# A change to a kernel

A Trainium2 kernel in Tile for eight cores. Each change is traced through the code before it is run; then its result is given, and at the end why.

## The inputs

From the reference program:

~~~python
kernel_name = 'mk_seq_preln_d1_jaxref_r2_288565'
~~~

The reference program's inputs, by name, type and shape, before any split over the cores:

~~~text
L0_attn_x: bfloat16 [4, 2048, 512]
L0_attn_ln_g: bfloat16 [512]
L0_attn_ln_b: bfloat16 [512]
L0_attn_W_qkv: bfloat16 [512, 1536]
L0_attn_b_qkv: bfloat16 [1536]
L0_attn_W_gate: bfloat16 [512, 512]
L0_attn_b_gate: bfloat16 [512]
L0_attn_W_proj: bfloat16 [512, 512]
L0_attn_b_proj: bfloat16 [512]
L0_ffn_U1: bfloat16 [512, 128]
L0_ffn_V1: bfloat16 [128, 2048]
L0_ffn_b1: bfloat16 [2048]
L0_ffn_U2: bfloat16 [2048, 128]
L0_ffn_V2: bfloat16 [128, 512]
L0_ffn_b2: bfloat16 [512]
~~~

## The kernel

This version passes the check below.

~~~python
from concourse import bass, mybir
from concourse.libnrt import (
    PhysicalAddress,
    get_dma_mask_from_physical,
    logical_to_physical_core_id,
)
from concourse.masks import make_identity
ACT = mybir.ActivationFunctionType
ALU = mybir.AluOpType
BF = mybir.dt.bfloat16
F32 = mybir.dt.float32
EPS = 1e-5
P = 128
D = 512
KT = 4
TOK = 1024
NCH = TOK // P
NH = 16
DFF = 2048
FT = DFF // P
def input_shard_spec():
    return {"L0_attn_x": (("core_a", "core_b"), "hbm", None)}
def _route(arm, rank):
    base = arm.logical - arm.logical % 8
    src = arm.pa.phys
    dst = logical_to_physical_core_id(base + rank, arm.node_id_4, trn_type="TRN2")
    pa = PhysicalAddress.from_phys(dst)
    return pa.pnc, pa.rid, get_dma_mask_from_physical(src, dst)
def _bits(x):
    return bin(x).count("1")
def kernel(tc, ins, outs):
    nc = tc.nc
    x = ins["L0_attn_x"].rearrange("b t d -> (b t) d")
    out = outs[0].rearrange("b t d -> (b t) d")
    MT = 256
    NM = TOK // MT
    CM = MT // P
    from contextlib import ExitStack
    with ExitStack() as es:
        cst = es.enter_context(tc.sbuf_pool(name="cst", bufs=1))
        wrk = es.enter_context(tc.sbuf_pool(name="wrk", bufs=2))
        ps2 = es.enter_context(tc.psum_pool(name="ps2", bufs=2))
        ps1 = es.enter_context(tc.psum_pool(name="ps1", bufs=4))
        sinit = cst.tile([P, 4, 33], F32, name="sinit")
        recv = [cst.tile([P, 7, CM, D], BF, name=f"recv{m}") for m in range(NM)]
        nc.gpsimd.memset(sinit[:], 0.0)
        cc = es.enter_context(
            tc.collective(
                replica_groups=[list(range(8))],
                shared_outs=[sinit[:]] + [r[:] for r in recv],
                sems=1 + NM,
            )
        )
        xt = cst.tile([P, NCH, D], BF, name="xt", tag="H1")
        xv = x.rearrange("(c p) d -> p c d", p=P)
        for c in range(0, NCH, 2):
            nc.sync.dma_start(out=xt[:, c : c + 2, :], in_=xv[:, c : c + 2, :])
        rows = cst.tile([40, P], BF, name="rows")
        r0 = 0
        for nm in ("L0_attn_b_qkv", "L0_attn_b_gate", "L0_attn_ln_g", "L0_attn_ln_b", "L0_ffn_b1"):
            n = ins[nm].shape[0] // P
            nc.scalar.dma_start(out=rows[r0 : r0 + n, :], in_=ins[nm].rearrange("(n p) -> n p", p=P))
            r0 += n
        wqkv = ins["L0_attn_W_qkv"].rearrange("(k p) n -> p k n", p=P)
        def wload(name, src, eng, n=D, k=KT):
            t = cst.tile([P, k, n], BF, name=name)
            eng.dma_start(out=t[:], in_=src)
            return t
        wg = wload("wg", ins["L0_attn_W_gate"].rearrange("(k p) n -> p k n", p=P), nc.scalar)
        wk = wload("wk", wqkv[:, :, D : 2 * D], nc.sync)
        wv = wload("wv", wqkv[:, :, 2 * D : 3 * D], nc.scalar)
        def bcast(name, src, eng):
            t = cst.tile([P, D], BF, name=name)
            eng.dma_start(out=t[:], in_=src.partition_broadcast(P))
            return t
        bv = bcast("bv", ins["L0_attn_b_qkv"][2 * D : 3 * D], nc.scalar)
        bproj = bcast("bproj", ins["L0_attn_b_proj"][:], nc.scalar)
        b2 = bcast("b2", ins["L0_ffn_b2"][:], nc.scalar)
        wq = wload("wq", wqkv[:, :, 0:D], nc.sync)
        wp = wload("wp", ins["L0_attn_W_proj"].rearrange("(k p) n -> p k n", p=P), nc.sync)
        u1 = wload("u1", ins["L0_ffn_U1"].rearrange("(k p) n -> p k n", p=P), nc.sync, n=P)
        v1 = cst.tile([P, DFF], BF, name="v1")
        nc.sync.dma_start(out=v1[:], in_=ins["L0_ffn_V1"][:])
        u2 = wload("u2", ins["L0_ffn_U2"].rearrange("(k p) n -> p k n", p=P), nc.sync, n=P, k=FT)
        v2 = cst.tile([P, D], BF, name="v2")
        nc.sync.dma_start(out=v2[:], in_=ins["L0_ffn_V2"][:])
        ident = cst.tile([P, P], BF, name="ident")
        make_identity(nc, ident[:])
        mask = cst.tile([P, P], BF, name="mask")
        nc.gpsimd.memset(mask[:], 1.0)
        nc.gpsimd.affine_select(
            out=mask[:], in_=mask[:], pattern=[[1, P]], compare_op=ALU.is_ge, fill=0.0,
            base=0, channel_multiplier=-1,
        )
        ones = cst.tile([P, P], BF, name="ones")
        nc.gpsimd.memset(ones[:], 1.0)
        mhalf = cst.tile([P, 16], F32, name="mhalf")
        nc.gpsimd.memset(mhalf[:], -0.5)
        bias = cst.tile([P, 40], F32, name="bias")
        bps = ps1.tile([P, 512], BF, name="bps", tag="n")
        nc.tensor.transpose(bps[:, 0:40], rows[:], ident[0:40, 0:40])
        nc.vector.tensor_copy(bias[:], bps[:, 0:40])
        bq_c, bk_c, bg_c, lg_c, lb_c, b1_c = 0, 4, 12, 16, 20, 24
        y1 = cst.tile([P, NCH, D], BF, name="y1", tag="A")
        idr = cst.tile([P, NCH, 2, P], BF, name="idr", tag="I")
        mv = cst.tile([P, NCH, 2], F32, name="mv")
        HB = 4
        y1T = cst.tile([P, KT, TOK], BF, name="y1T", tag="B")
        y2T = cst.tile([P, KT, TOK], BF, name="y2T", tag="C")
        for h in range(NCH // HB):
            cs = slice(h * HB, (h + 1) * HB)
            for c in range(h * HB, (h + 1) * HB):
                st = wrk.tile([P, 6], F32, name="st", tag="st")
                nc.vector.bn_stats(st[:], xt[:, c, :])
                nc.vector.bn_aggr(mv[:, c, :], st[:])
            arg = wrk.tile([P, 2, HB], F32, name="arg", tag="arg")
            pw = wrk.tile([P, 2, HB], F32, name="pw", tag="pw")
            var = mv[:, cs, 1]
            nc.vector.tensor_scalar(arg[:, 0, :], var, EPS, None, op0=ALU.add)
            nc.vector.scalar_tensor_tensor(arg[:, 1, :], arg[:, 0, :], EPS, var, op0=ALU.mult, op1=ALU.add)
            nc.gpsimd.tensor_tensor(
                pw[:].rearrange("p a b -> p (a b)"), arg[:].rearrange("p a b -> p (a b)"),
                mhalf[:, 0 : 2 * HB], op=ALU.pow,
            )
            r2 = wrk.tile([P, HB], F32, name="r2", tag="r2")
            nc.vector.tensor_tensor(r2[:], pw[:, 0, :], arg[:, 0, :], op=ALU.mult)
            nc.vector.tensor_tensor(r2[:], r2[:], pw[:, 1, :], op=ALU.mult)
            for j in range(HB):
                c = h * HB + j
                nc.vector.tensor_scalar(
                    y1[:, c, :], xt[:, c, :], mv[:, c, 0:1], pw[:, 0, j : j + 1],
                    op0=ALU.subtract, op1=ALU.mult,
                )
                nc.vector.tensor_copy(idr[:, c, 0, :], ident[:])
                nc.vector.tensor_scalar(idr[:, c, 1, :], ident[:], r2[:, j : j + 1], None, op0=ALU.mult)
            for kt in range(KT):
                tp = ps2.tile([P, HB, 2, P], F32, name="tp", tag="w")
                for j in range(HB):
                    c = h * HB + j
                    nc.tensor.matmul(
                        tp[:, j].rearrange("p a b -> p (a b)"),
                        lhsT=y1[:, c, kt * P : (kt + 1) * P],
                        rhs=idr[:, c].rearrange("p a b -> p (a b)"),
                        start=True, stop=True,
                    )
                ts = slice(h * HB * P, (h + 1) * HB * P)
                nc.scalar.copy(y1T[:, kt, ts].rearrange("p (j t) -> p j t", j=HB), tp[:, :, 0, :])
                nc.vector.tensor_scalar(
                    y2T[:, kt, ts].rearrange("p (j t) -> p j t", j=HB), tp[:, :, 1, :],
                    bias[:, lg_c + kt : lg_c + kt + 1], bias[:, lb_c + kt : lb_c + kt + 1],
                    op0=ALU.mult, op1=ALU.add,
                )
        gate = cst.tile([P, KT, TOK], BF, name="gate", tag="H0")
        NW = 2
        W = TOK // NW
        rec = cst.tile([P, NCH], F32, name="rec")
        rr = cst.tile([P, TOK], BF, name="rr")
        drec = cst.tile([P, NCH, P], BF, name="drec", tag="I")
        def proj_T(w, m, wi, src):
            ps = ps1.tile([P, W], F32, name="pj", tag="n")
            for kt in range(KT):
                nc.tensor.matmul(
                    ps[:], lhsT=w[:, kt, m * P : (m + 1) * P], rhs=src[:, kt, wi * W : (wi + 1) * W],
                    start=(kt == 0), stop=(kt == KT - 1),
                )
            return ps
        for wi in range(NW):
            for m in range(KT):
                ps = proj_T(wg, m, wi, y1T)
                nc.scalar.activation(
                    gate[:, m, wi * W : (wi + 1) * W], ps[:], ACT.Sigmoid,
                    bias=bias[:, bg_c + m : bg_c + m + 1],
                )
            mps = ps1.tile([P, 512], F32, name="mps", tag="n")
            nchw = W // P
            for j in range(nchw):
                c = wi * nchw + j
                for kt in range(KT):
                    nc.tensor.matmul(
                        mps[:, j : j + 1], lhsT=gate[:, kt, c * P : (c + 1) * P], rhs=ones[:, 0:1],
                        start=(j == 0 and kt == 0), stop=(j == nchw - 1 and kt == KT - 1), skip_group_check=True,
                    )
            cw = slice(wi * nchw, (wi + 1) * nchw)
            gm = wrk.tile([P, nchw], F32, name="gm", tag="gm")
            nc.vector.tensor_scalar(gm[:], mps[:, 0:nchw], 1.0 / D, EPS, op0=ALU.mult, op1=ALU.add)
            nc.vector.reciprocal(rec[:, cw], gm[:])
            rps = ps1.tile([P, 512], F32, name="rps", tag="n")
            for j in range(nchw):
                c = wi * nchw + j
                nc.vector.tensor_scalar(drec[:, c, :], ident[:], rec[:, c : c + 1], None, op0=ALU.mult)
                nc.tensor.matmul(rps[:, j * P : (j + 1) * P], lhsT=ones[:], rhs=drec[:, c, :], start=True, stop=True)
            nc.vector.tensor_copy(rr[:, wi * W : (wi + 1) * W], rps[:])
            for m in range(KT):
                sl = gate[:, m, wi * W : (wi + 1) * W]
                nc.vector.tensor_tensor(sl, sl, rr[:, wi * W : (wi + 1) * W], op=ALU.mult)
        kT = cst.tile([P, KT, TOK], BF, name="kT")
        qT = cst.tile([P, KT, TOK], BF, name="qT", tag="B")
        def qk(dst, w, bcol, m, wi):
            ps = proj_T(w, m, wi, y2T)
            sl = slice(wi * W, (wi + 1) * W)
            u = wrk.tile([P, W], BF, name="u", tag="u", bufs=3)
            nc.scalar.activation(u[:], ps[:], ACT.Relu, bias=bias[:, bcol + m : bcol + m + 1])
            nc.vector.tensor_tensor(u[:], u[:], gate[:, m, sl], op=ALU.mult)
            nc.vector.tensor_tensor(u[:], u[:], u[:], op=ALU.mult)
            nc.gpsimd.tensor_scalar(dst[:, m, sl], u[:], 1.0, EPS, op0=ALU.mult, op1=ALU.add)
        va = cst.tile([P, NCH, NH, 33], BF, name="va")
        nc.gpsimd.memset(va[:, :, :, 32:33], 1.0)
        ktok = cst.tile([P, NCH, D], BF, name="ktok", tag="A")
        kvs = cst.tile([P, NCH, 4, 33], F32, name="kvs")
        for wi in range(NW):
            for m in range(KT):
                qk(kT, wk, bk_c, m, wi)
            for c in range(wi * (W // P), (wi + 1) * (W // P)):
                ps = ps1.tile([P, 512], F32, name="vps", tag="n")
                for kt in range(KT):
                    nc.tensor.matmul(
                        ps[:], lhsT=y2T[:, kt, c * P : (c + 1) * P], rhs=wv[:, kt, :],
                        start=(kt == 0), stop=(kt == KT - 1),
                    )
                nc.vector.tensor_tensor(
                    va[:, c, :, 0:32], ps[:].rearrange("p (h e) -> p h e", e=32),
                    bv[:].rearrange("p (h e) -> p h e", e=32), op=ALU.add,
                )
                kps = ps1.tile([P, 512], BF, name="kps", tag="n")
                for g in range(4):
                    nc.tensor.transpose(kps[:, g * P : (g + 1) * P], kT[:, g, c * P : (c + 1) * P], ident[:])
                nc.scalar.copy(ktok[:, c, :], kps[:])
                kv = ps1.tile([P, 4, 33], F32, name="kv", tag="n")
                for g in range(4):
                    for i in range(4):
                        h = 4 * g + i
                        nc.tensor.matmul(
                            kv[32 * i : 32 * i + 32, g, :], lhsT=ktok[:, c, h * 32 : h * 32 + 32], rhs=va[:, c, h, :],
                            start=(g == 0), stop=(g == 3), skip_group_check=True,
                        )
                if c == 0:
                    nc.vector.tensor_copy(kvs[:, 0], kv[:])
                else:
                    nc.vector.tensor_tensor(kvs[:, c], kvs[:, c - 1], kv[:], op=ALU.add)
        for arm in tc.SwitchCoreId([mybir.EngineType.Pool], n=256):
            rank = arm.logical % 8
            if rank % 2 == 0:
                pid, rid, msk = _route(arm, rank + 1)
                cc.remote_dma(
                    sinit[:].rearrange("p a b -> p (a b)"), kvs[:, NCH - 1].rearrange("p a b -> p (a b)"),
                    remote_sem=cc.sems[0], pid=pid, routing_id=rid, dma_engine_mask=msk,
                )
            else:
                me = logical_to_physical_core_id(arm.logical - 1, arm.node_id_4, trn_type="TRN2")
                cc.wait_inc(cc.sems[0], _bits(get_dma_mask_from_physical(me, arm.pa.phys)), acquire=[sinit[:]])
        for wi in range(NW):
            for m in range(KT):
                qk(qT, wq, bq_c, m, wi)
        stt = cst.tile([P, NCH, 4, 33], BF, name="stt")
        nc.vector.tensor_copy(stt[:, 0], sinit[:])
        for c in range(1, NCH):
            nc.vector.tensor_tensor(stt[:, c], kvs[:, c - 1], sinit[:], op=ALU.add)
        xb = cst.tile([P, NCH, D], F32, name="xb")
        for c in range(NCH):
            nc.gpsimd.tensor_tensor(xb[:, c, :], xt[:, c, :], bproj[:], op=ALU.add)
        x1 = xb
        res = cst.tile([P, NM, CM, D], BF, name="res", tag="C")
        for mac in range(NM):
            oT = wrk.tile([P, KT, MT], BF, name="oT", tag="oT")
            mv2 = wrk.tile([P, CM, 2], F32, name="mv2", tag="mv2")
            for cj in range(CM):
                c = mac * CM + cj
                tsl = slice(c * P, (c + 1) * P)
                o = wrk.tile([P, D], BF, name="o", tag="o")
                ov = o[:].rearrange("p (g i d) -> p i g d", i=4, d=32)
                for ip in range(2):
                    O = ps2.tile([P, 2, 512], F32, name="O", tag="w")
                    scs = []
                    for par in range(2):
                        i = 2 * ip + par
                        rs = slice(32 * i, 32 * i + 32)
                        sp = ps1.tile([P, 4, P], F32, name="sp", tag="n")
                        for g in range(4):
                            nc.tensor.matmul(sp[:, g, :], lhsT=kT[rs, g, tsl], rhs=qT[rs, g, tsl], start=True, stop=True)
                        sc = wrk.tile([P, 4, P], BF, name="sc", tag="sc", bufs=4)
                        if par == 0:
                            nc.vector.tensor_tensor(
                                sc[:], sp[:], mask[:].unsqueeze(1).to_broadcast([P, 4, P]), op=ALU.mult
                            )
                        else:
                            nc.scalar.copy(sc[:], sp[:])
                            nc.gpsimd.affine_select(
                                out=sc[:], in_=sc[:], pattern=[[0, 4], [1, P]], compare_op=ALU.is_ge,
                                fill=0.0, base=0, channel_multiplier=-1,
                            )
                        scs.append(sc)
                    for par in range(2):
                        i = 2 * ip + par
                        rs = slice(32 * i, 32 * i + 32)
                        for g in range(4):
                            nc.tensor.matmul(
                                O[:, par, g * 33 : (g + 1) * 33], lhsT=qT[rs, g, tsl], rhs=stt[rs, c, g, :],
                                start=(g == 0), stop=False, skip_group_check=True,
                            )
                    for par in range(2):
                        i = 2 * ip + par
                        for g in range(4):
                            nc.tensor.matmul(
                                O[:, par, g * 33 : (g + 1) * 33], lhsT=scs[par][:, g, :], rhs=va[:, c, 4 * g + i, :],
                                start=False, stop=(g == 3), skip_group_check=True,
                            )
                    Ov = O[:, :, 0:132].rearrange("p a (g e) -> p a g e", e=33)
                    den = wrk.tile([P, 2, 4], F32, name="den", tag="den")
                    nc.vector.tensor_scalar(den[:], Ov[:, :, :, 32], EPS, None, op0=ALU.add)
                    nc.vector.reciprocal(den[:], den[:])
                    nc.vector.tensor_tensor(
                        ov[:, 2 * ip : 2 * ip + 2], Ov[:, :, :, 0:32],
                        den[:].unsqueeze(3).to_broadcast([P, 2, 4, 32]), op=ALU.mult,
                    )
                ops = ps1.tile([P, 512], BF, name="ops", tag="n")
                for g in range(4):
                    nc.tensor.transpose(ops[:, g * P : (g + 1) * P], o[:, g * P : (g + 1) * P], ident[:])
                nc.scalar.copy(oT[:, :, cj * P : (cj + 1) * P], ops[:].rearrange("p (g t) -> p g t", g=4))
                pp = ps1.tile([P, 512], F32, name="pp", tag="n")
                for kt in range(KT):
                    nc.tensor.matmul(
                        pp[:], lhsT=oT[:, kt, cj * P : (cj + 1) * P], rhs=wp[:, kt, :],
                        start=(kt == 0), stop=(kt == KT - 1),
                    )
                nc.vector.tensor_tensor(x1[:, c, :], pp[:], xb[:, c, :], op=ALU.add)
                st = wrk.tile([P, 6], F32, name="st2", tag="st")
                nc.vector.bn_stats(st[:], x1[:, c, :])
                nc.vector.bn_aggr(mv2[:, cj, :], st[:])
            ve = wrk.tile([P, CM], F32, name="ve", tag="ve")
            nc.vector.tensor_scalar(ve[:], mv2[:, :, 1], EPS, None, op0=ALU.add)
            nc.gpsimd.tensor_tensor(ve[:], ve[:], mhalf[:, 0:CM], op=ALU.pow)
            yT = wrk.tile([P, KT, MT], BF, name="yT", tag="yT")
            for cj in range(CM):
                c = mac * CM + cj
                y = wrk.tile([P, D], BF, name="y", tag="y")
                nc.vector.tensor_scalar(
                    y[:], x1[:, c, :], mv2[:, cj, 0:1], ve[:, cj : cj + 1], op0=ALU.subtract, op1=ALU.mult
                )
                nc.gpsimd.tensor_tensor(x1[:, c, :], x1[:, c, :], b2[:], op=ALU.add)
                yps = ps1.tile([P, 512], BF, name="yps", tag="n")
                for g in range(4):
                    nc.tensor.transpose(yps[:, g * P : (g + 1) * P], y[:, g * P : (g + 1) * P], ident[:])
                nc.vector.tensor_copy(yT[:, :, cj * P : (cj + 1) * P], yps[:].rearrange("p (g t) -> p g t", g=4))
            Pp = ps1.tile([P, MT], F32, name="Pp", tag="n")
            for kt in range(KT):
                nc.tensor.matmul(Pp[:], lhsT=u1[:, kt, :], rhs=yT[:, kt, :], start=(kt == 0), stop=(kt == KT - 1))
            PT = wrk.tile([P, MT], BF, name="PT", tag="PT")
            nc.vector.tensor_copy(PT[:], Pp[:])
            H = cst.tile([P, FT, MT], BF, name="H", tag=f"H{mac % 2}")
            Qp = ps1.tile([P, MT], F32, name="Qp", tag="n")
            for f in range(FT):
                hp = ps1.tile([P, MT], F32, name="hp", tag="n")
                nc.tensor.matmul(hp[:], lhsT=v1[:, f * P : (f + 1) * P], rhs=PT[:], start=True, stop=True)
                nc.scalar.activation(H[:, f, :], hp[:], ACT.Gelu_apprx_tanh, bias=bias[:, b1_c + f : b1_c + f + 1])
                nc.tensor.matmul(Qp[:], lhsT=u2[:, f, :], rhs=H[:, f, :], start=(f == 0), stop=(f == FT - 1))
            QT = wrk.tile([P, MT], BF, name="QT", tag="QT")
            nc.vector.tensor_copy(QT[:], Qp[:])
            for cj in range(CM):
                c = mac * CM + cj
                fp = ps1.tile([P, 512], F32, name="fp", tag="n")
                nc.tensor.matmul(fp[:], lhsT=QT[:, cj * P : (cj + 1) * P], rhs=v2[:], start=True, stop=True)
                nc.vector.tensor_tensor(res[:, mac, cj, :], fp[:], x1[:, c, :], op=ALU.add)
            for arm in tc.SwitchCoreId([mybir.EngineType.Pool, mybir.EngineType.SP], n=256):
                rank = arm.logical % 8
                base = arm.logical - rank
                if rank:
                    pid, rid, msk = _route(arm, 0)
                    cc.remote_dma(
                        recv[mac][:, rank - 1].rearrange("p c d -> p (c d)"),
                        res[:, mac].rearrange("p c d -> p (c d)"),
                        remote_sem=cc.sems[1 + mac], pid=pid, routing_id=rid, dma_engine_mask=msk,
                    )
                else:
                    inc = 0
                    for r in range(1, 8):
                        src = logical_to_physical_core_id(base + r, arm.node_id_4, trn_type="TRN2")
                        inc += _bits(get_dma_mask_from_physical(src, arm.pa.phys))
                    nc.sync.dma_start(
                        out=out[mac * MT : (mac + 1) * MT, :].rearrange("(c p) d -> p c d", p=P), in_=res[:, mac]
                    )
                    cc.wait_inc(cc.sems[1 + mac], inc, acquire=[recv[mac][:]])
                    ow = out.rearrange("(r m c p) d -> m p r c d", r=8, m=NM, p=P)[mac]
                    for r in range(1, 8):
                        nc.sync.dma_start(out=ow[:, r], in_=recv[mac][:, r - 1])
~~~

## The check

Each version is built for the chip and then run in the instruction-level simulator with its race detector on. The run must end, and the outputs must be finite and agree with the reference within bounds. A version can fail by a data race, a semaphore race, a deadlock, NaN or inf, wrong values, a read of memory that it has not written, or a refusal by the build. The simulator fills memory that was never written with NaN and refuses most reads of bytes that still belong to an earlier tile. Tile gives a tile its slot at its first write; tiles of one tag take their slots in the order in which the code first writes them, while other ready work may be reordered; a deadlock over slots is found when the kernel is built. The race detector takes semaphore waits and drains, with what follows from them, as order. Queue order serves between TensorE's matmuls and transposes, except in the row-tile case below; on another engine it does not order a compute instruction's write after an earlier compute instruction's read, whatever the distance. It also counts as data races, when nothing orders them, two engines on one PSUM bank and 32-partition quadrant, reads included; two matmuls from different row tiles of one tiling mode into one bank and quadrant; and two Pool instructions in which different Q7 cores both read or both write the same 16 partitions, the cores being counted from each operand's start partition. A wait on an engine's compute instruction covers its earlier compute instructions. Most reads of SBUF or PSUM bytes last written under another tensor's name are refused, padding included.

## Change 1, to the kernel above

~~~diff
--- before.py
+++ after.py
@@ -1,9 +1,5 @@
+from contextlib import ExitStack
 from concourse import bass, mybir
-from concourse.libnrt import (
-    PhysicalAddress,
-    get_dma_mask_from_physical,
-    logical_to_physical_core_id,
-)
 from concourse.masks import make_identity
 ACT = mybir.ActivationFunctionType
 ALU = mybir.AluOpType
@@ -20,37 +16,34 @@
 FT = DFF // P
 def input_shard_spec():
     return {"L0_attn_x": (("core_a", "core_b"), "hbm", None)}
-def _route(arm, rank):
-    base = arm.logical - arm.logical % 8
-    src = arm.pa.phys
-    dst = logical_to_physical_core_id(base + rank, arm.node_id_4, trn_type="TRN2")
-    pa = PhysicalAddress.from_phys(dst)
-    return pa.pnc, pa.rid, get_dma_mask_from_physical(src, dst)
-def _bits(x):
-    return bin(x).count("1")
 def kernel(tc, ins, outs):
     nc = tc.nc
     x = ins["L0_attn_x"].rearrange("b t d -> (b t) d")
     out = outs[0].rearrange("b t d -> (b t) d")
-    MT = 256
-    NM = TOK // MT
-    CM = MT // P
-    from contextlib import ExitStack
+    MACS = ((0, 1), (2, 3), (4, 5), (6, 7))
+    NM = len(MACS)
     with ExitStack() as es:
         cst = es.enter_context(tc.sbuf_pool(name="cst", bufs=1))
         wrk = es.enter_context(tc.sbuf_pool(name="wrk", bufs=2))
-        ps2 = es.enter_context(tc.psum_pool(name="ps2", bufs=2))
-        ps1 = es.enter_context(tc.psum_pool(name="ps1", bufs=4))
-        sinit = cst.tile([P, 4, 33], F32, name="sinit")
-        recv = [cst.tile([P, 7, CM, D], BF, name=f"recv{m}") for m in range(NM)]
-        nc.gpsimd.memset(sinit[:], 0.0)
+        psO = es.enter_context(tc.psum_pool(name="psO", bufs=1))
+        psn = es.enter_context(tc.psum_pool(name="psn", bufs=2))
+        psh = es.enter_context(tc.psum_pool(name="psh", bufs=1))
+        kin = cst.tile([P, 9, 132], F32, name="kin")
+        recv = [cst.tile([P, 8, len(m) * D], BF, name=f"recv{i}") for i, m in enumerate(MACS)]
+        nc.gpsimd.memset(kin[:, 0:1, :], 0.0)
         cc = es.enter_context(
             tc.collective(
                 replica_groups=[list(range(8))],
-                shared_outs=[sinit[:]] + [r[:] for r in recv],
+                shared_outs=[kin[:, 1:9, :]] + [r[:] for r in recv],
                 sems=1 + NM,
             )
         )
+        pid = nc.vector.partition_id()
+        tbl = cst.tile([P, 8], F32, name="tbl")
+        nc.gpsimd.memset(tbl[:], 0.0)
+        nc.gpsimd.memset(tbl[:].rearrange("p (a b) -> p a b", b=2)[:, :, 1:2], 1.0)
+        sel = cst.tile([P, 1], F32, name="sel")
+        nc.vector.tensor_copy(sel[:], tbl[:, bass.ds(pid, 1)])
         xt = cst.tile([P, NCH, D], BF, name="xt", tag="H1")
         xv = x.rearrange("(c p) d -> p c d", p=P)
         for c in range(0, NCH, 2):
@@ -66,17 +59,16 @@
             t = cst.tile([P, k, n], BF, name=name)
             eng.dma_start(out=t[:], in_=src)
             return t
-        wg = wload("wg", ins["L0_attn_W_gate"].rearrange("(k p) n -> p k n", p=P), nc.scalar)
-        wk = wload("wk", wqkv[:, :, D : 2 * D], nc.sync)
-        wv = wload("wv", wqkv[:, :, 2 * D : 3 * D], nc.scalar)
         def bcast(name, src, eng):
             t = cst.tile([P, D], BF, name=name)
             eng.dma_start(out=t[:], in_=src.partition_broadcast(P))
             return t
-        bv = bcast("bv", ins["L0_attn_b_qkv"][2 * D : 3 * D], nc.scalar)
-        bproj = bcast("bproj", ins["L0_attn_b_proj"][:], nc.scalar)
-        b2 = bcast("b2", ins["L0_ffn_b2"][:], nc.scalar)
+        wg = wload("wg", ins["L0_attn_W_gate"].rearrange("(k p) n -> p k n", p=P), nc.sync)
+        wk = wload("wk", wqkv[:, :, D : 2 * D], nc.sync)
+        wv = wload("wv", wqkv[:, :, 2 * D : 3 * D], nc.sync)
+        bv = bcast("bv", ins["L0_attn_b_qkv"][2 * D : 3 * D], nc.sync)
         wq = wload("wq", wqkv[:, :, 0:D], nc.sync)
+        bproj = bcast("bproj", ins["L0_attn_b_proj"][:], nc.sync)
         wp = wload("wp", ins["L0_attn_W_proj"].rearrange("(k p) n -> p k n", p=P), nc.sync)
         u1 = wload("u1", ins["L0_ffn_U1"].rearrange("(k p) n -> p k n", p=P), nc.sync, n=P)
         v1 = cst.tile([P, DFF], BF, name="v1")
@@ -84,109 +76,107 @@
         u2 = wload("u2", ins["L0_ffn_U2"].rearrange("(k p) n -> p k n", p=P), nc.sync, n=P, k=FT)
         v2 = cst.tile([P, D], BF, name="v2")
         nc.sync.dma_start(out=v2[:], in_=ins["L0_ffn_V2"][:])
+        b2 = bcast("b2", ins["L0_ffn_b2"][:], nc.sync)
         ident = cst.tile([P, P], BF, name="ident")
         make_identity(nc, ident[:])
-        mask = cst.tile([P, P], BF, name="mask")
-        nc.gpsimd.memset(mask[:], 1.0)
-        nc.gpsimd.affine_select(
-            out=mask[:], in_=mask[:], pattern=[[1, P]], compare_op=ALU.is_ge, fill=0.0,
-            base=0, channel_multiplier=-1,
-        )
+        mhalf = cst.tile([P, 16], F32, name="mhalf")
+        nc.gpsimd.memset(mhalf[:], -0.5)
         ones = cst.tile([P, P], BF, name="ones")
         nc.gpsimd.memset(ones[:], 1.0)
-        mhalf = cst.tile([P, 16], F32, name="mhalf")
-        nc.gpsimd.memset(mhalf[:], -0.5)
+        warm = cst.tile([P, 1], BF, name="warm")
+        nc.scalar.activation(warm[:], ones[:, 0:1], ACT.Sigmoid)
         bias = cst.tile([P, 40], F32, name="bias")
-        bps = ps1.tile([P, 512], BF, name="bps", tag="n")
+        bps = psh.tile([P, 512], BF, name="bps", tag="h")
         nc.tensor.transpose(bps[:, 0:40], rows[:], ident[0:40, 0:40])
         nc.vector.tensor_copy(bias[:], bps[:, 0:40])
         bq_c, bk_c, bg_c, lg_c, lb_c, b1_c = 0, 4, 12, 16, 20, 24
         y1 = cst.tile([P, NCH, D], BF, name="y1", tag="A")
-        idr = cst.tile([P, NCH, 2, P], BF, name="idr", tag="I")
+        idr = cst.tile([P, NCH, P], BF, name="idr")
         mv = cst.tile([P, NCH, 2], F32, name="mv")
         HB = 4
         y1T = cst.tile([P, KT, TOK], BF, name="y1T", tag="B")
         y2T = cst.tile([P, KT, TOK], BF, name="y2T", tag="C")
-        for h in range(NCH // HB):
-            cs = slice(h * HB, (h + 1) * HB)
-            for c in range(h * HB, (h + 1) * HB):
+        def ln_in(c0, nb):
+            cs = slice(c0, c0 + nb)
+            for c in range(c0, c0 + nb):
                 st = wrk.tile([P, 6], F32, name="st", tag="st")
                 nc.vector.bn_stats(st[:], xt[:, c, :])
                 nc.vector.bn_aggr(mv[:, c, :], st[:])
-            arg = wrk.tile([P, 2, HB], F32, name="arg", tag="arg")
-            pw = wrk.tile([P, 2, HB], F32, name="pw", tag="pw")
+            arg = wrk.tile([P, 2, nb], F32, name="arg", tag="arg")
+            pw = wrk.tile([P, 2, nb], F32, name="pw", tag="pw")
             var = mv[:, cs, 1]
             nc.vector.tensor_scalar(arg[:, 0, :], var, EPS, None, op0=ALU.add)
             nc.vector.scalar_tensor_tensor(arg[:, 1, :], arg[:, 0, :], EPS, var, op0=ALU.mult, op1=ALU.add)
             nc.gpsimd.tensor_tensor(
                 pw[:].rearrange("p a b -> p (a b)"), arg[:].rearrange("p a b -> p (a b)"),
-                mhalf[:, 0 : 2 * HB], op=ALU.pow,
+                mhalf[:, 0 : 2 * nb], op=ALU.pow,
             )
-            r2 = wrk.tile([P, HB], F32, name="r2", tag="r2")
-            nc.vector.tensor_tensor(r2[:], pw[:, 0, :], arg[:, 0, :], op=ALU.mult)
-            nc.vector.tensor_tensor(r2[:], r2[:], pw[:, 1, :], op=ALU.mult)
-            for j in range(HB):
-                c = h * HB + j
+            r2 = wrk.tile([P, nb], F32, name="r2", tag="r2")
+            for j in range(nb):
+                c = c0 + j
                 nc.vector.tensor_scalar(
                     y1[:, c, :], xt[:, c, :], mv[:, c, 0:1], pw[:, 0, j : j + 1],
                     op0=ALU.subtract, op1=ALU.mult,
                 )
-                nc.vector.tensor_copy(idr[:, c, 0, :], ident[:])
-                nc.vector.tensor_scalar(idr[:, c, 1, :], ident[:], r2[:, j : j + 1], None, op0=ALU.mult)
+            nc.vector.tensor_tensor(r2[:], pw[:, 0, :], arg[:, 0, :], op=ALU.mult)
+            nc.vector.tensor_tensor(r2[:], r2[:], pw[:, 1, :], op=ALU.mult)
+            for j in range(nb):
+                nc.vector.tensor_scalar(idr[:, c0 + j, :], ident[:], r2[:, j : j + 1], None, op0=ALU.mult)
+        def ln_T(h):
+            ts = slice(h * HB * P, (h + 1) * HB * P)
             for kt in range(KT):
-                tp = ps2.tile([P, HB, 2, P], F32, name="tp", tag="w")
+                t1 = psn.tile([P, 512], F32, name="t1", tag="s")
+                t2 = psn.tile([P, 512], F32, name="t2", tag="n")
                 for j in range(HB):
                     c = h * HB + j
-                    nc.tensor.matmul(
-                        tp[:, j].rearrange("p a b -> p (a b)"),
-                        lhsT=y1[:, c, kt * P : (kt + 1) * P],
-                        rhs=idr[:, c].rearrange("p a b -> p (a b)"),
-                        start=True, stop=True,
-                    )
-                ts = slice(h * HB * P, (h + 1) * HB * P)
-                nc.scalar.copy(y1T[:, kt, ts].rearrange("p (j t) -> p j t", j=HB), tp[:, :, 0, :])
-                nc.vector.tensor_scalar(
-                    y2T[:, kt, ts].rearrange("p (j t) -> p j t", j=HB), tp[:, :, 1, :],
-                    bias[:, lg_c + kt : lg_c + kt + 1], bias[:, lb_c + kt : lb_c + kt + 1],
-                    op0=ALU.mult, op1=ALU.add,
-                )
+                    lw = y1[:, c, kt * P : (kt + 1) * P]
+                    nc.tensor.matmul(t1[:, j * P : (j + 1) * P], lhsT=lw, rhs=ident[:], start=True, stop=True)
+                    nc.tensor.matmul(t2[:, j * P : (j + 1) * P], lhsT=lw, rhs=idr[:, c, :], start=True, stop=True)
+                nc.scalar.copy(y1T[:, kt, ts], t1[:])
+                g_ap = bias[:, lg_c + kt : lg_c + kt + 1]
+                b_ap = bias[:, lb_c + kt : lb_c + kt + 1]
+                if kt % 2 == 0:
+                    nc.vector.tensor_scalar(y2T[:, kt, ts], t2[:], g_ap, b_ap, op0=ALU.mult, op1=ALU.add)
+                else:
+                    nc.scalar.activation(y2T[:, kt, ts], t2[:], ACT.Identity, scale=g_ap, bias=b_ap)
         gate = cst.tile([P, KT, TOK], BF, name="gate", tag="H0")
         NW = 2
         W = TOK // NW
+        NCW = W // P
         rec = cst.tile([P, NCH], F32, name="rec")
         rr = cst.tile([P, TOK], BF, name="rr")
-        drec = cst.tile([P, NCH, P], BF, name="drec", tag="I")
+        drec = cst.tile([P, NCH, P], BF, name="drec")
         def proj_T(w, m, wi, src):
-            ps = ps1.tile([P, W], F32, name="pj", tag="n")
+            ps = psn.tile([P, W], F32, name="pj", tag="n")
             for kt in range(KT):
                 nc.tensor.matmul(
                     ps[:], lhsT=w[:, kt, m * P : (m + 1) * P], rhs=src[:, kt, wi * W : (wi + 1) * W],
                     start=(kt == 0), stop=(kt == KT - 1),
                 )
             return ps
-        for wi in range(NW):
+        def gate_a(wi):
             for m in range(KT):
                 ps = proj_T(wg, m, wi, y1T)
                 nc.scalar.activation(
                     gate[:, m, wi * W : (wi + 1) * W], ps[:], ACT.Sigmoid,
                     bias=bias[:, bg_c + m : bg_c + m + 1],
                 )
-            mps = ps1.tile([P, 512], F32, name="mps", tag="n")
-            nchw = W // P
-            for j in range(nchw):
-                c = wi * nchw + j
+        def gate_b(wi):
+            mps = psh.tile([P, 512], F32, name="mps", tag="Q")
+            for j in range(NCW):
+                c = wi * NCW + j
                 for kt in range(KT):
                     nc.tensor.matmul(
                         mps[:, j : j + 1], lhsT=gate[:, kt, c * P : (c + 1) * P], rhs=ones[:, 0:1],
-                        start=(j == 0 and kt == 0), stop=(j == nchw - 1 and kt == KT - 1), skip_group_check=True,
+                        start=(j == 0 and kt == 0), stop=(j == NCW - 1 and kt == KT - 1), skip_group_check=True,
                     )
-            cw = slice(wi * nchw, (wi + 1) * nchw)
-            gm = wrk.tile([P, nchw], F32, name="gm", tag="gm")
-            nc.vector.tensor_scalar(gm[:], mps[:, 0:nchw], 1.0 / D, EPS, op0=ALU.mult, op1=ALU.add)
+            cw = slice(wi * NCW, (wi + 1) * NCW)
+            gm = wrk.tile([P, NCW], F32, name="gm", tag="gm")
+            nc.vector.tensor_scalar(gm[:], mps[:, 0:NCW], 1.0 / D, EPS, op0=ALU.mult, op1=ALU.add)
             nc.vector.reciprocal(rec[:, cw], gm[:])
-            rps = ps1.tile([P, 512], F32, name="rps", tag="n")
-            for j in range(nchw):
-                c = wi * nchw + j
+            rps = psh.tile([P, 512], F32, name="rps", tag="Q")
+            for j in range(NCW):
+                c = wi * NCW + j
                 nc.vector.tensor_scalar(drec[:, c, :], ident[:], rec[:, c : c + 1], None, op0=ALU.mult)
                 nc.tensor.matmul(rps[:, j * P : (j + 1) * P], lhsT=ones[:], rhs=drec[:, c, :], start=True, stop=True)
             nc.vector.tensor_copy(rr[:, wi * W : (wi + 1) * W], rps[:])
@@ -204,77 +194,100 @@
             nc.vector.tensor_tensor(u[:], u[:], u[:], op=ALU.mult)
             nc.gpsimd.tensor_scalar(dst[:, m, sl], u[:], 1.0, EPS, op0=ALU.mult, op1=ALU.add)
         va = cst.tile([P, NCH, NH, 33], BF, name="va")
-        nc.gpsimd.memset(va[:, :, :, 32:33], 1.0)
         ktok = cst.tile([P, NCH, D], BF, name="ktok", tag="A")
         kvs = cst.tile([P, NCH, 4, 33], F32, name="kvs")
-        for wi in range(NW):
-            for m in range(KT):
-                qk(kT, wk, bk_c, m, wi)
-            for c in range(wi * (W // P), (wi + 1) * (W // P)):
-                ps = ps1.tile([P, 512], F32, name="vps", tag="n")
-                for kt in range(KT):
+        def v_tok(c):
+            ps = psn.tile([P, 512], F32, name="vps", tag="s")
+            for kt in range(KT):
+                nc.tensor.matmul(
+                    ps[:], lhsT=y2T[:, kt, c * P : (c + 1) * P], rhs=wv[:, kt, :],
+                    start=(kt == 0), stop=(kt == KT - 1),
+                )
+            nc.vector.tensor_tensor(
+                va[:, c, :, 0:32], ps[:].rearrange("p (h e) -> p h e", e=32),
+                bv[:].rearrange("p (h e) -> p h e", e=32), op=ALU.add,
+            )
+        def kv_sum(c):
+            kps = psh.tile([P, 512], BF, name="kps", tag="h")
+            for g in range(4):
+                nc.tensor.transpose(kps[:, g * P : (g + 1) * P], kT[:, g, c * P : (c + 1) * P], ident[:])
+            nc.scalar.copy(ktok[:, c, :], kps[:])
+            kv = psh.tile([P, 4, 33], F32, name="kv", tag="Q")
+            for g in range(4):
+                for i in range(4):
+                    h = 4 * g + i
                     nc.tensor.matmul(
-                        ps[:], lhsT=y2T[:, kt, c * P : (c + 1) * P], rhs=wv[:, kt, :],
-                        start=(kt == 0), stop=(kt == KT - 1),
+                        kv[32 * i : 32 * i + 32, g, :], lhsT=ktok[:, c, h * 32 : h * 32 + 32], rhs=va[:, c, h, :],
+                        start=(g == 0), stop=(g == 3), skip_group_check=True,
                     )
-                nc.vector.tensor_tensor(
-                    va[:, c, :, 0:32], ps[:].rearrange("p (h e) -> p h e", e=32),
-                    bv[:].rearrange("p (h e) -> p h e", e=32), op=ALU.add,
-                )
-                kps = ps1.tile([P, 512], BF, name="kps", tag="n")
-                for g in range(4):
-                    nc.tensor.transpose(kps[:, g * P : (g + 1) * P], kT[:, g, c * P : (c + 1) * P], ident[:])
-                nc.scalar.copy(ktok[:, c, :], kps[:])
-                kv = ps1.tile([P, 4, 33], F32, name="kv", tag="n")
-                for g in range(4):
-                    for i in range(4):
-                        h = 4 * g + i
-                        nc.tensor.matmul(
-                            kv[32 * i : 32 * i + 32, g, :], lhsT=ktok[:, c, h * 32 : h * 32 + 32], rhs=va[:, c, h, :],
-                            start=(g == 0), stop=(g == 3), skip_group_check=True,
-                        )
-                if c == 0:
-                    nc.vector.tensor_copy(kvs[:, 0], kv[:])
-                else:
-                    nc.vector.tensor_tensor(kvs[:, c], kvs[:, c - 1], kv[:], op=ALU.add)
-        for arm in tc.SwitchCoreId([mybir.EngineType.Pool], n=256):
-            rank = arm.logical % 8
-            if rank % 2 == 0:
-                pid, rid, msk = _route(arm, rank + 1)
-                cc.remote_dma(
-                    sinit[:].rearrange("p a b -> p (a b)"), kvs[:, NCH - 1].rearrange("p a b -> p (a b)"),
-                    remote_sem=cc.sems[0], pid=pid, routing_id=rid, dma_engine_mask=msk,
-                )
+            if c == 0:
+                nc.vector.tensor_copy(kvs[:, 0], kv[:])
             else:
-                me = logical_to_physical_core_id(arm.logical - 1, arm.node_id_4, trn_type="TRN2")
-                cc.wait_inc(cc.sems[0], _bits(get_dma_mask_from_physical(me, arm.pa.phys)), acquire=[sinit[:]])
+                nc.vector.tensor_tensor(kvs[:, c], kvs[:, c - 1], kv[:], op=ALU.add)
+        for c0 in range(0, NCH, 2):
+            ln_in(c0, 2)
+        nc.gpsimd.memset(va[:, :, :, 32:33], 1.0)
+        mask = cst.tile([P, P], BF, name="mask")
+        nc.gpsimd.memset(mask[:], 1.0)
+        nc.gpsimd.affine_select(
+            out=mask[:], in_=mask[:], pattern=[[1, P]], compare_op=ALU.is_ge, fill=0.0,
+            base=0, channel_multiplier=-1,
+        )
+        ln_T(0)
+        gate_a(0)
+        ln_T(1)
+        gate_b(0)
+        gate_a(1)
+        for m in range(KT):
+            qk(kT, wk, bk_c, m, 0)
+        gate_b(1)
+        for c in range(NCW):
+            v_tok(c)
+        for m in range(KT):
+            qk(kT, wk, bk_c, m, 1)
+        for c in range(NCW):
+            kv_sum(c)
+            v_tok(NCW + c)
+        for c in range(NCW):
+            kv_sum(NCW + c)
+        inc = cc.remote_dma_broadcast_einops(
+            kin[:, 1:9, :], kvs[:, NCH - 1].rearrange("p a b -> p (a b)"),
+            remote_sem=cc.sems[0], repeat="R p f -> S p R f",
+        )
+        cc.wait_inc(cc.sems[0], inc, acquire=[kin[:, 1:9, :]])
         for wi in range(NW):
             for m in range(KT):
                 qk(qT, wq, bq_c, m, wi)
+        xb = cst.tile([P, NCH, D], F32, name="xb")
+        for c in range(NCH):
+            nc.gpsimd.tensor_tensor(xb[:, c, :], xt[:, c, :], bproj[:], op=ALU.add)
+        x1 = xb
+        sinit = cst.tile([P, 4, 33], F32, name="sinit")
+        nc.vector.tensor_scalar(
+            sinit[:].rearrange("p a b -> p (a b)"), kin[:, bass.ds(pid, 1), :].rearrange("p a b -> p (a b)"),
+            sel[:, 0:1], None, op0=ALU.mult,
+        )
         stt = cst.tile([P, NCH, 4, 33], BF, name="stt")
         nc.vector.tensor_copy(stt[:, 0], sinit[:])
         for c in range(1, NCH):
             nc.vector.tensor_tensor(stt[:, c], kvs[:, c - 1], sinit[:], op=ALU.add)
-        xb = cst.tile([P, NCH, D], F32, name="xb")
-        for c in range(NCH):
-            nc.gpsimd.tensor_tensor(xb[:, c, :], xt[:, c, :], bproj[:], op=ALU.add)
-        x1 = xb
-        res = cst.tile([P, NM, CM, D], BF, name="res", tag="C")
-        for mac in range(NM):
-            oT = wrk.tile([P, KT, MT], BF, name="oT", tag="oT")
-            mv2 = wrk.tile([P, CM, 2], F32, name="mv2", tag="mv2")
-            for cj in range(CM):
-                c = mac * CM + cj
+        def attn(mac):
+            chunks = MACS[mac]
+            n = len(chunks)
+            mt = n * P
+            oT = wrk.tile([P, KT, mt], BF, name="oT", tag="oT")
+            mv2 = wrk.tile([P, n, 2], F32, name="mv2", tag="mv2")
+            for cj, c in enumerate(chunks):
                 tsl = slice(c * P, (c + 1) * P)
                 o = wrk.tile([P, D], BF, name="o", tag="o")
                 ov = o[:].rearrange("p (g i d) -> p i g d", i=4, d=32)
                 for ip in range(2):
-                    O = ps2.tile([P, 2, 512], F32, name="O", tag="w")
+                    O = psO.tile([P, 2, 512], F32, name="O", tag="O")
                     scs = []
                     for par in range(2):
                         i = 2 * ip + par
                         rs = slice(32 * i, 32 * i + 32)
-                        sp = ps1.tile([P, 4, P], F32, name="sp", tag="n")
+                        sp = psn.tile([P, 4, P], F32, name="sp", tag="s")
                         for g in range(4):
                             nc.tensor.matmul(sp[:, g, :], lhsT=kT[rs, g, tsl], rhs=qT[rs, g, tsl], start=True, stop=True)
                         sc = wrk.tile([P, 4, P], BF, name="sc", tag="sc", bufs=4)
@@ -297,6 +310,7 @@
                                 O[:, par, g * 33 : (g + 1) * 33], lhsT=qT[rs, g, tsl], rhs=stt[rs, c, g, :],
                                 start=(g == 0), stop=False, skip_group_check=True,
                             )
+                    yield
                     for par in range(2):
                         i = 2 * ip + par
                         for g in range(4):
@@ -312,11 +326,13 @@
                         ov[:, 2 * ip : 2 * ip + 2], Ov[:, :, :, 0:32],
                         den[:].unsqueeze(3).to_broadcast([P, 2, 4, 32]), op=ALU.mult,
                     )
-                ops = ps1.tile([P, 512], BF, name="ops", tag="n")
+                    yield
+                ops = psn.tile([P, 512], BF, name="ops", tag="n")
                 for g in range(4):
                     nc.tensor.transpose(ops[:, g * P : (g + 1) * P], o[:, g * P : (g + 1) * P], ident[:])
                 nc.scalar.copy(oT[:, :, cj * P : (cj + 1) * P], ops[:].rearrange("p (g t) -> p g t", g=4))
-                pp = ps1.tile([P, 512], F32, name="pp", tag="n")
+                yield
+                pp = psn.tile([P, 512], F32, name="pp", tag="n")
                 for kt in range(KT):
                     nc.tensor.matmul(
                         pp[:], lhsT=oT[:, kt, cj * P : (cj + 1) * P], rhs=wp[:, kt, :],
@@ -326,59 +342,79 @@
                 st = wrk.tile([P, 6], F32, name="st2", tag="st")
                 nc.vector.bn_stats(st[:], x1[:, c, :])
                 nc.vector.bn_aggr(mv2[:, cj, :], st[:])
-            ve = wrk.tile([P, CM], F32, name="ve", tag="ve")
+                yield
+            ve = wrk.tile([P, n], F32, name="ve", tag="ve")
             nc.vector.tensor_scalar(ve[:], mv2[:, :, 1], EPS, None, op0=ALU.add)
-            nc.gpsimd.tensor_tensor(ve[:], ve[:], mhalf[:, 0:CM], op=ALU.pow)
-            yT = wrk.tile([P, KT, MT], BF, name="yT", tag="yT")
-            for cj in range(CM):
-                c = mac * CM + cj
+            nc.gpsimd.tensor_tensor(ve[:], ve[:], mhalf[:, 0:n], op=ALU.pow)
+            yT = wrk.tile([P, KT, mt], BF, name="yT", tag="yT")
+            yTs[mac] = yT
+            for cj, c in enumerate(chunks):
                 y = wrk.tile([P, D], BF, name="y", tag="y")
                 nc.vector.tensor_scalar(
                     y[:], x1[:, c, :], mv2[:, cj, 0:1], ve[:, cj : cj + 1], op0=ALU.subtract, op1=ALU.mult
                 )
                 nc.gpsimd.tensor_tensor(x1[:, c, :], x1[:, c, :], b2[:], op=ALU.add)
-                yps = ps1.tile([P, 512], BF, name="yps", tag="n")
+                yps = psn.tile([P, 512], BF, name="yps", tag="n")
                 for g in range(4):
                     nc.tensor.transpose(yps[:, g * P : (g + 1) * P], y[:, g * P : (g + 1) * P], ident[:])
-                nc.vector.tensor_copy(yT[:, :, cj * P : (cj + 1) * P], yps[:].rearrange("p (g t) -> p g t", g=4))
-            Pp = ps1.tile([P, MT], F32, name="Pp", tag="n")
+                nc.scalar.copy(yT[:, :, cj * P : (cj + 1) * P], yps[:].rearrange("p (g t) -> p g t", g=4))
+                yield
+        yTs = {}
+        def ffn(mac):
+            chunks = MACS[mac]
+            mt = len(chunks) * P
+            yT = yTs[mac]
+            Pp = psh.tile([P, 512], F32, name="Pp", tag="Q")
             for kt in range(KT):
-                nc.tensor.matmul(Pp[:], lhsT=u1[:, kt, :], rhs=yT[:, kt, :], start=(kt == 0), stop=(kt == KT - 1))
-            PT = wrk.tile([P, MT], BF, name="PT", tag="PT")
-            nc.vector.tensor_copy(PT[:], Pp[:])
-            H = cst.tile([P, FT, MT], BF, name="H", tag=f"H{mac % 2}")
-            Qp = ps1.tile([P, MT], F32, name="Qp", tag="n")
+                nc.tensor.matmul(Pp[:, 0:mt], lhsT=u1[:, kt, :], rhs=yT[:, kt, :], start=(kt == 0), stop=(kt == KT - 1))
+            PT = wrk.tile([P, mt], BF, name="PT", tag="PT")
+            nc.vector.tensor_copy(PT[:], Pp[:, 0:mt])
+            yield
+            H = cst.tile([P, FT, mt], BF, name="H", tag=f"H{mac % 2}")
+            Qp = psh.tile([P, 512], F32, name="Qp", tag="Q")
+            def q_acc(f):
+                nc.tensor.matmul(Qp[:, 0:mt], lhsT=u2[:, f, :], rhs=H[:, f, :], start=(f == 0), stop=(f == FT - 1))
+            hp = None
             for f in range(FT):
-                hp = ps1.tile([P, MT], F32, name="hp", tag="n")
-                nc.tensor.matmul(hp[:], lhsT=v1[:, f * P : (f + 1) * P], rhs=PT[:], start=True, stop=True)
-                nc.scalar.activation(H[:, f, :], hp[:], ACT.Gelu_apprx_tanh, bias=bias[:, b1_c + f : b1_c + f + 1])
-                nc.tensor.matmul(Qp[:], lhsT=u2[:, f, :], rhs=H[:, f, :], start=(f == 0), stop=(f == FT - 1))
-            QT = wrk.tile([P, MT], BF, name="QT", tag="QT")
-            nc.vector.tensor_copy(QT[:], Qp[:])
-            for cj in range(CM):
-                c = mac * CM + cj
-                fp = ps1.tile([P, 512], F32, name="fp", tag="n")
+                if f % 2 == 0:
+                    hp = psh.tile([P, 2, 256], F32, name="hp", tag="h")
+                ho = hp[:, f % 2, 0:mt]
+                nc.tensor.matmul(ho, lhsT=v1[:, f * P : (f + 1) * P], rhs=PT[:], start=True, stop=True)
+                nc.scalar.activation(H[:, f, :], ho, ACT.Gelu_apprx_tanh, bias=bias[:, b1_c + f : b1_c + f + 1])
+                if f:
+                    q_acc(f - 1)
+                yield
+            q_acc(FT - 1)
+            QT = wrk.tile([P, mt], BF, name="QT", tag="QT")
+            nc.vector.tensor_copy(QT[:], Qp[:, 0:mt])
+            yield
+            res = wrk.tile([P, len(chunks), D], BF, name="res", tag="res")
+            for cj, c in enumerate(chunks):
+                fp = psn.tile([P, 512], F32, name="fp", tag="n")
                 nc.tensor.matmul(fp[:], lhsT=QT[:, cj * P : (cj + 1) * P], rhs=v2[:], start=True, stop=True)
-                nc.vector.tensor_tensor(res[:, mac, cj, :], fp[:], x1[:, c, :], op=ALU.add)
-            for arm in tc.SwitchCoreId([mybir.EngineType.Pool, mybir.EngineType.SP], n=256):
-                rank = arm.logical % 8
-                base = arm.logical - rank
-                if rank:
-                    pid, rid, msk = _route(arm, 0)
-                    cc.remote_dma(
-                        recv[mac][:, rank - 1].rearrange("p c d -> p (c d)"),
-                        res[:, mac].rearrange("p c d -> p (c d)"),
-                        remote_sem=cc.sems[1 + mac], pid=pid, routing_id=rid, dma_engine_mask=msk,
-                    )
-                else:
-                    inc = 0
-                    for r in range(1, 8):
-                        src = logical_to_physical_core_id(base + r, arm.node_id_4, trn_type="TRN2")
-                        inc += _bits(get_dma_mask_from_physical(src, arm.pa.phys))
-                    nc.sync.dma_start(
-                        out=out[mac * MT : (mac + 1) * MT, :].rearrange("(c p) d -> p c d", p=P), in_=res[:, mac]
-                    )
-                    cc.wait_inc(cc.sems[1 + mac], inc, acquire=[recv[mac][:]])
-                    ow = out.rearrange("(r m c p) d -> m p r c d", r=8, m=NM, p=P)[mac]
-                    for r in range(1, 8):
-                        nc.sync.dma_start(out=ow[:, r], in_=recv[mac][:, r - 1])
+                nc.vector.tensor_tensor(res[:, cj, :], fp[:], x1[:, c, :], op=ALU.add)
+                yield
+            inc = cc.remote_dma_broadcast_einops(
+                recv[mac][:], res[:].rearrange("p c d -> p (c d)"),
+                remote_sem=cc.sems[1 + mac], repeat="R p f -> S p R f",
+            )
+            cc.wait_inc(cc.sems[1 + mac], inc, acquire=[recv[mac][:]])
+            ow = out.rearrange("(r c p) d -> c p r d", r=8, p=P)
+            rv = recv[mac][:].rearrange("p r (c d) -> p r c d", d=D)
+            for cj, c in enumerate(chunks):
+                nc.sync.dma_start(out=ow[c], in_=rv[:, :, cj, :])
+            yield
+        def weave(a, b, nb):
+            done_a = done_b = False
+            while not (done_a and done_b):
+                if not done_a:
+                    done_a = next(a, 1) == 1
+                for _ in range(nb):
+                    if not done_b:
+                        done_b = next(b, 1) == 1
+        for _ in attn(0):
+            pass
+        for m in range(1, NM):
+            weave(attn(m), ffn(m - 1), 2)
+        for _ in ffn(NM - 1):
+            pass
~~~

### Trace

1. The diff, hunk by hunk.
- Imports: the physical-address helpers and `_route` go. `MACS` holds four pairs of chunks, NM stays 4.
- Pools: PSUM becomes `psO` (bufs 1, tag O), `psn` (bufs 2, tags s and n) and `psh` (bufs 1, tags h and Q). `sinit` is replaced as landing buffer by `kin` [P,9,132] F32, and `recv` grows from 7 to 8 rows each.
- New `pid`, `tbl`, `sel`. Load queues move from scalar to sync.
- New `warm`. `idr` becomes [P,8,128] without a shared tag. `drec` also loses tag "I".
- Layer norm, gate, value and key-value code become functions, and the PSUM tags change.
- The paired remote DMA becomes `remote_dma_broadcast_einops` into `kin[:, 1:9, :]`, then `wait_inc` on `sems[0]`.
- `sinit` is now computed from `kin` and `sel`.
- `attn` and `ffn` become generators joined by `weave`. `res` moves from `cst` tag C to `wrk` (two slots).
- Every core now receives and writes all rows of `out`.

2. PSUM space. O is [P,2,512] F32, 4 KiB or two banks, times 1. Tags s and n give 2+2 banks, and h and Q give 1+1. The total is 2+4+2 = 8 banks, exactly the eight the Trainium skill gives in its PSUM page. This fits.

3. Does tag Q with one slot deadlock? In `gate_b`, `mps` is read into `gm` before `rps` is first written, and `rps` ends at the copy into `rr`. In `ffn`, `Pp` ends at `nc.vector.tensor_copy(PT[:], Pp[:, 0:mt])`, and `Qp` is first written at f=1 through `q_acc(0)`. `attn` takes no Q and no h. There is no cycle.

4. `hp` on tag h: f=0 writes half 0, f=1 half 1, f=2 takes a new tile after both activations read. At f=15 it is half 1 of the eighth tile, then `q_acc(15)` closes the group. `start=True` on half 1 clears bits but no data of half 0, and nothing accumulates in `hp`. Bank sharing between ACT's read and the next matmul lies inside one tile, so Tile orders it.

5. Does a yield split a slot's holder from its reader in a harmful way? O is held across one yield. In that gap `ffn` runs two steps, using h and Q. `fp`, `ops`, `pp` and `yps` are each written and read within one step. `weave` stops correctly, since a plain yield returns None and only the default gives 1. `yTs[mac]` is read on the first `next`, after `attn(m-1)` is exhausted.

6. Row tiles: `sp` for i=0 and i=1 are different tiles, each with a bank of its own while it is live. `O[:, par]` takes one row tile per bank (i = 2*ip+par), then full K=128 matmuls, which are another tiling mode. Within one tile no pair of row tiles from one mode meets in a bank, and a later tile on the same banks waits for the last use of the earlier one.

7. Indices of the selection. Rank R's state lands at `kin[:, 1+R]`. Core `pid` reads row `pid`, so rank pid−1. For pid=1 that is rank 0, with sel 1.0. For pid=4 it is rank 3 times 0. For pid=0 it is row 0, memset to zero. For pid=7 it is rank 6, with sel 1.0. Every row is written before the read: row 0 by the memset and rows 1 to 8 under the `acquire`. Finite times zero is zero, so the values are right.

8. Output: `ow[c]` is [p, r, d] and `rv[:, :, cj, :]` is [p, r, d]. For mac 3, c is 6 and 7. The rows match r*1024 + c*128 + p. Whether the eight cores' `out` are separate memories is not printed; the old code sent everything to rank 0 for its write, which suits separate ones.

9. `res` slot reuse: mac 2 writes the slot mac 0's broadcast reads. The body of `remote_dma_broadcast_einops` is not printed, so whether the read releases the slot cannot be settled here.

10. SBUF space per partition, since several buffers grew. Large `cst` tiles:
- `recv`: 8 × 1024 × 2 = 16384, times 4 = 65536.
- `xb`: 8 × 512 × 4 = 16384.
- Tags A, B, C, H0, H1 and `kT`: 6 × 8192 = 49152.
- These make 131072.

Weights: five of 4096 = 20480, three broadcasts 3072, `u1` 1024, `v1` 4096, `u2` 4096, `v2` 1024, together 33792. The running sum is 164864.

State: `va` 8448, `kvs` 4224, `stt` 2112, `sinit` 528, `kin` 4752, together 20064. The running sum is 184928.

`idr` 2048, `drec` 2048 and `rr` 2048 bring 191072.

Small tiles: `rows`, `ident`, `mask`, `ones` 1024; `mhalf` 64, `bias` 160, `mv` 64, `rec` 32, `tbl` 32, `sel` 4, `warm` 2. The `cst` total is 192454 before any padding.

11. `wrk` with two slots unless stated:
- `u` 3 × 1024 = 3072 and `sc` 4 × 1024 = 4096.
- `oT` 4096, `yT` 4096, `res` 2 × 2048 = 4096.
- `o` 2048, `y` 2048, `PT` 1024, `QT` 1024.
- `st` 48, `arg` 32, `pw` 32, `r2` 16, `gm` 32, `mv2` 32, `den` 64, `ve` 16, together 272.

The sum is 25872. The grand total is 192454 + 25872 = 218326 bytes.

12. The limit. The Trainium skill's SBUF page gives 224 KiB active on trn2, less 16 KiB of DMA-descriptor scratch: about 208 KiB, or about 212992 bytes. The new total is over by about 5334 bytes, and padding only adds.

13. Cross-check against the passing version. Taking away `kin` 4752, one `recv` row of 2048 in each of four (8192), `tbl`, `sel` and `warm` (38) and `res` in `wrk` (4096, formerly inside tag C) removes 17078. The wider `arg`, `pw` and `r2` return about 80. That leaves about 201328 bytes, under 212992. So the count agrees with a build that passes, and the growth of about 17000 bytes crosses the line.

14. Can any of it overlap? Both pools stay open in one `ExitStack` to the end. Each tag holds its slots for the pool's life, and the large `cst` tiles without a tag have distinct names. `y2T` still needs tag C although `res` left it, and `idr` with `drec` still sum to the old 4096. Nothing in the printed code lets `recv` share space.

15. Weighing. Slots, banks, indices and the selection hold as traced. The `res` reuse rests on an unseen helper. The space total is met at build time on every schedule, before any run, and exceeds the usable SBUF by about 5 KiB. The forecast is a refusal by the build for lack of SBUF, with some doubt left because the excess is smaller than the scratch reserve itself.

Verdict before the run: the build refuses it (chance of passing: 24 in 100).

### Result

The version was refused by the build.

~~~text
ValueError: Not enough space for pool "wrk" with 25.5 kb per partition, max_allocated=0 in MemoryType.SB. There was 19.8125 kb per partition left
Pool allocated at kernel.py:35
~~~

## Trying a fix

Steps 10 to 12 found the fault: `wrk` needs 25.5 kb and 19.8125 kb is left, so 5.6875 kb is missing. Returning `res` to tag C frees 4 kb in `wrk`. Returning `idr` and `drec` to one tag frees 2 kb in `cst`; neither touches the broadcast.

~~~diff
--- before.py
+++ after.py
@@ -92,5 +92,5 @@
         bq_c, bk_c, bg_c, lg_c, lb_c, b1_c = 0, 4, 12, 16, 20, 24
         y1 = cst.tile([P, NCH, D], BF, name="y1", tag="A")
-        idr = cst.tile([P, NCH, P], BF, name="idr")
+        idr = cst.tile([P, NCH, P], BF, name="idr", tag="I")
         mv = cst.tile([P, NCH, 2], F32, name="mv")
         HB = 4
@@ -146,5 +146,5 @@
         rec = cst.tile([P, NCH], F32, name="rec")
         rr = cst.tile([P, TOK], BF, name="rr")
-        drec = cst.tile([P, NCH, P], BF, name="drec")
+        drec = cst.tile([P, NCH, P], BF, name="drec", tag="I")
         def proj_T(w, m, wi, src):
             ps = psn.tile([P, W], F32, name="pj", tag="n")
@@ -361,4 +361,5 @@
                 yield
         yTs = {}
+        res = cst.tile([P, NM, 2, D], BF, name="res", tag="C")
         def ffn(mac):
             chunks = MACS[mac]
@@ -389,12 +390,11 @@
             nc.vector.tensor_copy(QT[:], Qp[:, 0:mt])
             yield
-            res = wrk.tile([P, len(chunks), D], BF, name="res", tag="res")
             for cj, c in enumerate(chunks):
                 fp = psn.tile([P, 512], F32, name="fp", tag="n")
                 nc.tensor.matmul(fp[:], lhsT=QT[:, cj * P : (cj + 1) * P], rhs=v2[:], start=True, stop=True)
-                nc.vector.tensor_tensor(res[:, cj, :], fp[:], x1[:, c, :], op=ALU.add)
+                nc.vector.tensor_tensor(res[:, mac, cj, :], fp[:], x1[:, c, :], op=ALU.add)
                 yield
             inc = cc.remote_dma_broadcast_einops(
-                recv[mac][:], res[:].rearrange("p c d -> p (c d)"),
+                recv[mac][:], res[:, mac].rearrange("p c d -> p (c d)"),
                 remote_sem=cc.sems[1 + mac], repeat="R p f -> S p R f",
             )
~~~

`wrk` falls to 21.5 kb and the space left rises to 21.8125 kb, so it fits with 320 bytes over. `drec` is first written in `gate_b(0)`, after the last read of `idr` in `ln_T(1)`. `res` is first written after the last query projection read `y2T`, and its four parts are never rewritten. The risk is a second fault behind the build error, in the register-indexed reads or the broadcasts; it weighs less than the closed count. Chance of passing: 76 in 100.

The patched version passed the check.

The pass confirms that 6144 bytes freed cover the 5824 missing, and shows no second fault; the patched version was not run on a chip. The patch cures the shortage. Neither half alone frees enough. It does change one argument of the final broadcast, whose source is now `res[:, mac]`; where the data lands and the count are as before. It gives up separate space: `drec` now waits for the last reads of `idr`, and `res` for those of `y2T`. The third slot of `u`, 1024 bytes, is another place to save, too small alone.

## Why change 1 failed

A pool's tags, each with all its slots, must fit in what the pools still open leave of each partition; the message states this for `wrk`. Small tiles count as 32 bytes, inferred from the match with 26112. Before the change the weights and `xb` took the same space, but `res` lived in the slot of `y2T`, `recv` had seven rows and `kin` did not exist, so the smaller sum protected them.

On a chip. The build refuses this version, so no program exists and nothing reaches a chip.

The trace in hindsight. Steps 10 to 12 decided it, and their sums 192454, 25872 and 218326 and the excess of about 5334 hold unpadded. The message's 5824 is 490 larger: 240 from rounding the small `wrk` tiles to 32 bytes, 250 on the `cst` side if the limit is 212992, of which rounding explains 90; the rest is not in the printed code. Step 13's 17078 and 201328 also hold. The result settles step 15's doubt about the scratch reserve. Steps 7 and 8 rested on the unprinted broadcast helper and on the unseen placement of `out`; the patched version keeps those lines and passed. Step 9's question about reusing a slot of `res` does not arise in it, since its four parts are written once each, so its pass does not answer that question.

To carry over. When a change widens receive buffers or moves a tile out of a shared tag into a rotating pool, add up every tag's slots in bytes per partition, with small tiles rounded up, against the usable SBUF.
